# A change to a kernel

A Trainium2 kernel in Tile. Each change is traced through the code before it is run; then its result is given, and at the end why.

## The inputs

From the reference program:

~~~python
kernel_name = 'mk_xattn_seq_d2_seqx_r4_39c4d2'
~~~

The reference program's inputs, by name, type and shape:

~~~text
x: float32 [16, 128, 512]
ctx_2048: float32 [16, 128, 512]
L0_xattn_ln1_w: float32 [512]
L0_xattn_ln1_b: float32 [512]
L0_xattn_ln2_w: float32 [512]
L0_xattn_ln2_b: float32 [512]
L0_xattn_maa_x: float32 [512]
L0_xattn_maa_w1: float32 [512, 160]
L0_xattn_maa_w2: float32 [5, 32, 512]
L0_xattn_maa_stack: float32 [1, 5, 512]
L0_xattn_time_decay: float32 [512]
L0_xattn_td_w1: float32 [512, 64]
L0_xattn_td_w2: float32 [64, 512]
L0_xattn_u: float32 [32, 16, 1]
L0_xattn_Wr: float32 [512, 512]
L0_xattn_Wk: float32 [512, 512]
L0_xattn_Wv: float32 [512, 512]
L0_xattn_Wg: float32 [512, 512]
L0_xattn_Wo: float32 [512, 512]
L0_xattn_gn_w: float32 [512]
L0_xattn_gn_b: float32 [512]
L0_xattn_ffn_maa_k: float32 [512]
L0_xattn_ffn_maa_r: float32 [512]
L0_xattn_Wfk: float32 [512, 512]
L0_xattn_Wfr: float32 [512, 512]
L0_xattn_Wfv: float32 [512, 512]
L1_xattn_Wn: float32 [128, 128]
L1_xattn_bn: float32 [128]
L1_xattn_Wm: float32 [128, 128]
L1_xattn_bm: float32 [128]
L1_xattn_Wl: float32 [128, 128]
L1_xattn_bl: float32 [128]
L1_xattn_Wo: float32 [128, 128]
L1_xattn_bo: float32 [128]
~~~

## The kernel

This version passes the check below.

~~~python
from contextlib import ExitStack, nullcontext
import concourse.bass as bass
import concourse.tile as tile
from concourse import mybir
from concourse._compat import with_exitstack
FP = mybir.dt.float32
FPR = mybir.dt.float32r
I32 = mybir.dt.int32
AF = mybir.ActivationFunctionType
ALU = mybir.AluOpType
AX = mybir.AxisListType
B, L, E, H, S = 16, 128, 512, 32, 16
EPS = 1e-5
(V_LN1W, V_LN1B, V_MAAX, V_TD, V_U, V_GNW, V_GNB, V_LN2W, V_LN2B, V_FMK, V_FMR) = range(11)
NV = 11
n = 2
G = B // n
NT = n * L
PRO = (1, 2, 4, 8, 16)
LEV = (4, 8, 16)
WOFF = {2: 0, 4: 64, 8: 96, 16: 112, 32: 120}
OFF = [0, 1, 2, 3, 4, 4]
ORDER = [3, 4, 2, 1, 0, 5]
DLY = [-0.2, 0.2, 0.0, 0.4, 0.8, 0.4]
EARLY = {0: [0, 1], 1: [2, 3], 2: [4, 5, 6, 7]}
LASTX = 2
@with_exitstack
def rwkv_xattn_kernel(ctx: ExitStack, tc: tile.TileContext, a: dict, out: bass.AP):
    nc = tc.nc
    const = ctx.enter_context(tc.tile_pool(name="const", bufs=1))
    small = ctx.enter_context(tc.tile_pool(name="small", bufs=4))
    ps = ctx.enter_context(tc.tile_pool(name="ps", bufs=1, space=bass.MemoryType.PSUM))
    dr = ctx.enter_context(tc.tile_pool(name="dr", bufs=2, space=bass.MemoryType.DRAM))
    sb = ctx.enter_context(tc.tile_pool(name="sb", bufs=2))
    sb1 = ctx.enter_context(tc.tile_pool(name="sb1", bufs=1))
    xpool = ctx.enter_context(tc.tile_pool(name="xp", bufs=2))
    PSB = dict(bx=2, c=2, lv=2, ls=1, la=1)
    def T(tag, g=None, last=None):
        if g == G - 1 and last:
            tag = last
        return dict(tag=tag, bufs=PSB[tag])
    def load(name, shape, dt=FP):
        t = const.tile(shape, dt, name=name)
        nc.sync.dma_start(out=t, in_=a[name])
        return t
    def loadx(g):
        x = xpool.tile([128, n, 512], FP, name="x")
        nc.sync.dma_start(out=x, in_=a["x"][n * g : n * g + n].rearrange("b t e -> t b e"))
        return [x[:, b] for b in range(n)]
    def loadxn(g):
        t = [sb.tile([128, 512], FP, name="xn") for _ in range(n)]
        for b in range(n):
            nc.sync.dma_start(out=t[b], in_=a["x"][n * g + b])
        return t
    x0 = loadxn(0)
    vec = load("vec", [128, NV, 4])
    ident = load("ident", [128, 128])
    st = load("st", [128, 2, 4, B])
    w1 = load("maa_w1", [128, 4, 160])
    LATE = dict(td_w1=[128, 4, 64], td_w2=[128, 512], l1w=[128, 4, 128], l1b=[128, 4], emat=[128, 32], bdm=[128, 8, 16],
                lvm=[128, 3, 16], dgm=[128, 32])
    late = {k: const.tile(v, I32 if k in ("lvm", "dgm") else FP, name=k) for k, v in LATE.items()}
    td1, td2, l1w, l1b, emat, bdm, lvm, dgm = late.values()
    WnT, WmT, Wl, WoT = (l1w[:, i, :] for i in range(4))
    wcT = const.tile([128, 128], FP, name="wcT")
    cb = const.tile([128, 1], FP, name="cb")
    def load_late():
        for k in late:
            nc.sync.dma_start(out=late[k], in_=a[k])
        nc.vector.tensor_scalar(vec[:, V_GNW : V_GNB + 1, :], vec[:, V_GNW : V_GNB + 1, :], 0.5, None, ALU.mult)
        pc = ps.tile([128, 512], FP, name="pc", **T("ls"))
        nc.tensor.matmul(pc[:, 0:128], lhsT=Wl, rhs=WoT, start=True, stop=True)
        nc.tensor.matmul(pc[:, 128:129], lhsT=WoT, rhs=l1b[:, 2:3], start=True, stop=True)
        nc.vector.tensor_copy(wcT, pc[:, 0:128])
        nc.vector.tensor_tensor(cb, pc[:, 128:129], l1b[:, 3:4], ALU.add)
    mhalf = const.tile([128, 1], FP, name="mhalf")
    nc.gpsimd.memset(mhalf, -0.5)
    halft = const.tile([128, 1], FP, name="halft")
    nc.gpsimd.memset(halft, 0.5)
    stk = [const.tile([98, 5, 256], FPR, name=f"sk{i}") for i in range(2)]
    KX = const.tile([128, 4 * n, 8, 64], FP, name="KX")
    VX = const.tile([128, 4, 4, 128], FP, name="VX")
    AM = const.tile([128, n, 32, 32], FP, name="AM")
    PP = const.tile([128, 4, 516], FP, name="PP")
    def clear():
        for sk in stk:
            nc.gpsimd.memset(sk[96:98].bitcast(FP), 1.0)
        nc.gpsimd.memset(PP.rearrange("p a f -> p (a f)"), 0.0)
        nc.gpsimd.memset(KX.rearrange("p a h s -> p (a h s)"), 0.0)
        nc.gpsimd.memset(VX.rearrange("p c q f -> p (c q f)"), 0.0)
        nc.gpsimd.memset(AM.rearrange("p b h s -> p (b h s)"), 0.0)
    D = {}
    def rownorm(dst, xap, tag, how, ssum=None):
        sm = lambda nm, w=1: small.tile([128, w], FP, name=nm, tag=tag + nm)
        rs, nb = sm("rs"), sm("nb")
        lin = lambda o, i, scale, bias: nc.vector.tensor_scalar(o, i, scale, bias, ALU.mult, ALU.add)
        if how == "dve":
            st6, mv = sm("st6", 6), sm("mv", 2)
            nc.vector.bn_stats(st6, xap)
            nc.vector.bn_aggr(mv, st6)
            lin(nb, mv[:, 0:1], -1.0, 0.0)
            lin(rs, mv[:, 1:2], 1.0, EPS)
        else:
            if ssum is None:
                ssum = sm("su")
                nc.scalar.activation(dst, xap, AF.Identity, accum_out=ssum)
            lin(nb, ssum, -1.0 / E, 0.0)
            sq = sm("sq")
            nc.scalar.activation(dst, xap, AF.Square, bias=nb, accum_out=sq)
            lin(rs, sq, 1.0 / E, EPS)
        D["pow"] = nc.gpsimd.tensor_tensor(rs, rs, mhalf[:, 0:1], ALU.pow).ins
        nc.vector.tensor_tensor(nb, nb, rs, ALU.mult)
        nc.scalar.activation(dst, xap, AF.Identity, bias=nb, scale=rs)
    def axpb(dst, x, vi, y):
        for cc in range(4):
            nc.vector.scalar_tensor_tensor(dst[:, cc], x[:, cc], vec[:, vi, cc : cc + 1], y[:, cc], ALU.mult, ALU.add)
    w2s = const.tile([98, 5, 512], FPR, name="w2s")
    def stack_w2():
        a2 = a["maa_w2"].rearrange("p f e -> p (f e)")
        ws = w2s.rearrange("p f e -> p (f e)")
        for i in range(3):
            c = slice(1024 * i, min(1024 * i + 1024, 2560))
            w2 = sb.tile([128, 1024], FP, name="w2", tag="wb")[:, 0 : c.stop - c.start]
            for r in range(3):
                nc.sync.dma_start(out=w2[32 * r : 32 * r + 32], in_=a2[:, c])
            nc.vector.tensor_copy(ws[0:96, c], w2[0:96])
            nc.vector.tensor_tensor(ws[32:64, c], w2[32:64], ws[32:64, c].bitcast(FP), ALU.subtract)
        ms = sb.tile([128, 1024], FP, name="ms", tag="wb")[0:5]
        nc.sync.dma_start(out=ms[:, 0:512], in_=a["maa_stack"].rearrange("p f e -> (p f) e"))
        msh = sb.tile([128, 512], FPR, name="msh", tag="wb")[0:5]
        nc.vector.tensor_copy(msh, ms[:, 0:512])
        msl = sb.tile([128, 512], FPR, name="msl", tag="wc")[0:5]
        nc.vector.tensor_tensor(msl, ms[:, 0:512], msh.bitcast(FP), ALU.subtract)
        msD = dr.tile([2, 5, 512], FP, name="msD", bufs=1)
        nc.sync.dma_start(out=msD[0], in_=msh.bitcast(FP))
        nc.sync.dma_start(out=msD[1], in_=msl.bitcast(FP))
        nc.sync.dma_start(out=w2s[96:98].bitcast(FP), in_=msD)
    wvc = dr.tile([2, 128, 2, 512], FP, name="wvc", bufs=1)
    def center_wv():
        for m2 in range(2):
            wvs = sb.tile([128, 2, 512], FP, name="wvs", tag="wb")
            nc.sync.dma_start(out=wvs, in_=a["Wv"][m2])
            wv = wvs.rearrange("p m (h j) -> p (m h) j", j=16)
            mj = small.tile([128, 64], FP, name="mj", bufs=1)
            nc.vector.tensor_reduce(mj, wv, AX.X, ALU.add)
            nc.vector.tensor_scalar(mj, mj, 1.0 / S, None, ALU.mult)
            nc.vector.tensor_tensor(wv, wv, mj[:, :, None].to_broadcast([128, 64, 16]), ALU.subtract)
            nc.sync.dma_start(out=wvc[m2], in_=wvs)
    JORD = [0, 3, 1, 2, 4]
    def norm_T(xs, sidx, vw, vb, g, xT, how, ssum):
        xn = []
        for b in range(n):
            t = xs[b] if how == "dve" else sb.tile([128, 512], FP, name="xn")
            rownorm(t, xs[b], "ln", how, ssum[b])
            xn.append(t)
        nc.gpsimd.tensor_copy(xT[:, :, :, 0], st[:, sidx, :, n * g : n * g + n])
        for c0 in range(0, 4, 2):
            pt = ps.tile([128, 2, n, 128], FP, name="pt", **T("c"))
            for c in range(2):
                for b in range(n):
                    nc.tensor.transpose(pt[:, c, b], xn[b][:, 128 * (c0 + c) : 128 * (c0 + c) + 128], ident)
            for c in range(2):
                cc = c0 + c
                nc.scalar.activation(xT[:, cc, :, 1:129], pt[:, c], AF.Identity,
                                     bias=vec[:, vb, cc : cc + 1], scale=vec[:, vw, cc : cc + 1])
    def wpair(nm, m2):
        late = nm in ("Wo", "Wfk", "Wfr", "Wfv")
        t = sb.tile([128, 2, 512], FP, name="wb", tag="wc" if late else "wb", bufs=2)
        nc.sync.dma_start(out=t, in_=wvc[m2] if nm == "Wv" else a[nm][m2])
        return t
    def proj(nm, xm, m2):
        pj = ps.tile([128, 2, NT], FP, name="pj", **T("bx"))
        wb = wpair(nm, m2).rearrange("p m (c f) -> p m c f", c=4)
        for m in range(2):
            for cc in range(4):
                nc.tensor.matmul(pj[:, m], lhsT=wb[:, m, cc, :], rhs=xm[:, cc], start=cc == 0, stop=cc == 3)
        return pj.rearrange("p c (b t) -> p c b t", b=n)
    def stageB(g):
        D.setdefault(g, {})
        yield
        x = x0 if g == 0 else loadxn(g)
        xaT = sb.tile([128, 4, n, 129], FP, name="xaT")
        norm_T(x, 1, V_LN1W, V_LN1B, g, xaT, "dve", (None, None))
        yield
        sx = sb.tile([128, 4, n, 128], FP, name="sx")
        nc.vector.tensor_tensor(sx, xaT[:, :, :, 0:128], xaT[:, :, :, 1:129], ALU.subtract)
        xq = sb1.tile([128, 4, n, 128], FP, name="xq", tag="gt")
        axpb(xq, sx, V_MAAX, xaT[:, :, :, 1:129])
        if g == 0:
            with tc.issue_after(D["pow"]):
                clear()
            stack_w2()
            load_late()
        p1 = ps.tile([128, 2, NT], FP, name="p1", **T("c"))
        for cc in range(4):
            nc.tensor.matmul(p1[:, 0], lhsT=w1[:, cc, 0:128], rhs=xq[:, cc], start=cc == 0, stop=cc == 3)
        for cc in range(4):
            for q in range(4):
                nc.tensor.matmul(p1[32 * q : 32 * q + 32, 1, 0:64], lhsT=w1[:, cc, 128:160],
                                 rhs=xq[:, cc, q // 2, 64 * (q % 2) : 64 * (q % 2) + 64], start=cc == 0, stop=cc == 3)
        hl = sb1.tile([128, 2, 2, NT], FPR, name="thhl", tag="gt")
        th = sb.tile([128, 2, NT], FP, name="th", tag="xn")
        for k, f in enumerate((NT, 64)):
            nc.scalar.activation(th[:, k, 0:f], p1[:, k, 0:f], AF.Tanh)
            nc.scalar.copy(hl[:, 0, k, 0:f], th[:, k, 0:f])
            nc.vector.tensor_tensor(hl[:, 1, k, 0:f], th[:, k, 0:f], hl[:, 0, k, 0:f].bitcast(FP), ALU.subtract)
        sk = stk[g % 2]
        for i, j in enumerate(JORD):
            for q in range(4 if j == 4 else 1):
                src, c = (slice(32 * q, 32 * q + 32), slice(64 * q, 64 * q + 64)) if j == 4 else (slice(32 * j, 32 * j + 32), slice(0, NT))
                o = slice(0, c.stop - c.start)
                nc.vector.tensor_copy(sk[0:32, j, c], hl[src, 0, j // 4, o])
                nc.scalar.copy(sk[32:64, j, c], hl[src, 0, j // 4, o])
                (nc.vector.tensor_copy if (i + q) % 2 else nc.scalar.copy)(sk[64:96, j, c], hl[src, 1, j // 4, o])
        D[g].update(xaT=xaT, sx=sx)
        if g == 0:
            center_wv()
        yield
    def stageB2(g):
        d = D[g]
        xaT, sx, sk = d["xaT"], d["sx"], stk[g % 2]
        mixed = {}
        def mix(j):
            t = mixed.pop(j) if j in mixed else mix_(j)
            i = JORD.index(j)
            if i < 4:
                mixed[JORD[i + 1]] = mix_(JORD[i + 1])
            return t
        def mix_(j):
            xm = sb.tile([128, 4, n, 128], FP, name="xm", tag="xm")
            for c2 in range(2):
                px = ps.tile([128, 2, NT], FP, name="px", **T("bx"))
                for c in range(2):
                    cc = 2 * c2 + c
                    nc.tensor.matmul(px[:, c], lhsT=w2s[:, j, 128 * cc : 128 * cc + 128], rhs=sk[:, j],
                                     start=True, stop=True)
                sl = slice(2 * c2, 2 * c2 + 2)
                nc.vector.tensor_tensor(xm[:, sl], px.rearrange("p c (b t) -> p c b t", b=n), sx[:, sl], ALU.mult)
                nc.vector.tensor_tensor(xm[:, sl], xm[:, sl], xaT[:, sl, :, 1:129], ALU.add)
            return xm
        def do_w():
            xm = mix(1)
            pd = ps.tile([128, L], FP, name="pd", **T("bx"))
            for cc in range(4):
                for b in range(n):
                    nc.tensor.matmul(pd[64 * b : 64 * b + 64], lhsT=td1[:, cc, :], rhs=xm[:, cc, b], start=cc == 0,
                                     stop=cc == 3)
            dt = sb1.tile([128, L], FP, name="dt")
            nc.scalar.activation(dt, pd, AF.Tanh)
            w = sb1.tile([128, 4, n, 128], FP, name="w")
            pw = [ps.tile([128, 4, L], FP, name="pw", **T("bx")) for _ in range(n)]
            for m in range(4):
                for b in range(n):
                    f = slice(64 * b, 64 * b + 64)
                    nc.tensor.matmul(pw[b][:, m], lhsT=td2[f, 128 * m : 128 * m + 128], rhs=dt[f], start=True, stop=True)
            for m in range(4):
                for b in range(n):
                    nc.scalar.activation(w[:, m, b], pw[b][:, m], AF.Exp, bias=vec[:, V_TD, m : m + 1])
            nc.scalar.activation(w, w, AF.Exp, scale=-1.0)
            d["w"] = w
        def chan(nm, j, name):
            xm = mix(j)
            t = sb.tile([128, 4, n, 128], FP, name=name)
            for m2 in range(2):
                nc.scalar.copy(t[:, 2 * m2 : 2 * m2 + 2], proj(nm, xm, m2))
            d[name] = t
        def do_v():
            xm = mix(2)
            wbs = [wpair("Wv", m2) for m2 in range(2)]
            vt = sb.tile([128, n, 512], FP, name="vt")
            for b in range(n):
                pv = ps.tile([128, 512], FP, name="pv", **T("bx"))
                for m in range(4):
                    nc.tensor.matmul(pv, lhsT=xm[:, m, b], rhs=wbs[m // 2][:, m % 2], start=m == 0, stop=m == 3)
                nc.scalar.copy(vt[:, b], pv)
            d["vt"] = vt
            vD = d["vD"] = dr.tile([128, n, 512], FP, name="vD")
            nc.sync.dma_start(out=vD, in_=vt)
        def do_g():
            xm = mix(4)
            gt = sb1.tile([128, 4, n, 128], FP, name="gt", tag="gt")
            for m2 in range(2):
                pj4 = proj("Wg", xm, m2)
                sl = slice(2 * m2, 2 * m2 + 2)
                nc.scalar.activation(gt[:, sl], pj4, AF.Tanh, scale=0.5)
                nc.vector.scalar_tensor_tensor(gt[:, sl], gt[:, sl], 1.0, pj4, ALU.add, ALU.mult)
            gD = dr.tile([128, 4, n, 128], FP, name="gD", bufs=4)
            d["last"] = nc.sync.dma_start(out=gD, in_=gt)
            d["gD"] = gD
        for j in JORD:
            (lambda: chan("Wk", 0, "k"), do_w, do_v, lambda: chan("Wr", 3, "r"), do_g)[j]()
            yield
    def stageR(g):
        d = D[g]
        k, r, w, vt = d["k"], d["r"], d["w"], d["vt"]
        wl = sb1.tile([128, 4 * n, 124], FP, name="wl")
        src = w.rearrange("p c b t -> p (c b) t")
        for m in PRO:
            v = src.rearrange("p a (k s) -> p a k s", s=2)
            dst = wl[:, :, WOFF[2 * m] : WOFF[2 * m] + 64 // m]
            nc.vector.tensor_tensor(dst, v[:, :, :, 0], v[:, :, :, 1], ALU.mult)
            src = dst
        kf, rf = (t.rearrange("p c b t -> p (c b) t") for t in (k, r))
        s0 = sb1.tile([128, n, 4, 16], FP, name="s0")
        nc.sync.dma_start(out=s0.rearrange("p b c j -> p (b c j)"), in_=a["s0"][g])
        sm = small.tile([128, n, 4], FP, name="sm")
        nc.vector.tensor_reduce(sm, s0, AX.X, ALU.add)
        nc.vector.tensor_scalar(sm, sm, 1.0 / S, None, ALU.mult)
        nc.vector.tensor_tensor(s0, s0, sm[:, :, :, None].to_broadcast([128, n, 4, 16]), ALU.subtract)
        dg = PP.rearrange("p a (s q) -> p a s q", s=4)
        four = lambda t, b, o, k: t[:, :, b].rearrange("p a (q s) -> p a s q", s=4)[:, :, o : o + k]
        ru = sb1.tile([128, 4, n, 128], FP, name="ru", tag="at")
        for cc in range(4):
            nc.scalar.activation(ru[:, cc], r[:, cc], AF.Identity, scale=vec[:, V_U, cc : cc + 1])
        def pairs(b):
            tt = lambda o, x, y: nc.vector.tensor_tensor(o, x, y, ALU.mult)
            tt(dg[:, :, :, 0:128:4], four(ru, b, 0, 4), four(k, b, 0, 4))
            tt(dg[:, :, 0:3, 1:129:4], four(r, b, 1, 3), four(k, b, 0, 3))
            kw = sb1.tile([128, 4, 2, 32], FP, name="kw")
            tt(kw, four(k, b, 0, 2), four(w, b, 1, 2))
            tt(dg[:, :, 0:2, 2:129:4], four(r, b, 2, 2), kw)
            tt(kw[:, :, 0], kw[:, :, 0], w[:, :, b, 2:128:4])
            tt(dg[:, :, 0, 3:129:4], r[:, :, b, 3:128:4], kw[:, :, 0])
            pq = ps.tile([128, 512], FP, name="pq", **T("lv"))
            for cc in range(4):
                nc.tensor.matmul(pq[32 * cc : 32 * cc + 32], lhsT=emat, rhs=PP[:, cc, 0:512], start=True, stop=True)
            pc = sb1.tile([128, 512], FP, name="pc4", tag="kt")
            nc.scalar.copy(pc, pq)
            p4 = ps.tile([128, 4, 4, 32], FP, name="p4", **T("lv"))
            for q in range(4):
                nc.tensor.transpose(p4[:, q].rearrange("p c h -> p (c h)"), pc[:, 128 * q : 128 * q + 128], ident)
            for cc in range(4):
                nc.vector.copy_predicated(
                    AM[:, b, 8 * cc : 8 * cc + 8].rearrange("p h (q s) -> p h q s", s=4),
                    dgm.rearrange("p (q s) -> p q s", s=4)[:, None].to_broadcast([128, 8, 8, 4]),
                    p4[:, :, cc, 0:8].rearrange("p s h -> p h s")[:, :, None].to_broadcast([128, 8, 8, 4]))
        def expand(li):
            m = LEV[li]
            ks = sb1.tile([128, 4 * n, 64], FP, name="ks", tag="sq")
            nc.scalar.copy(ks.rearrange("p a (q m) -> p a q m", m=m),
                           kf.rearrange("p a (q s m) -> p a q s m", s=2, m=m)[:, :, :, 0])
            for h in range(8):
                p = slice(16 * h, 16 * h + 16)
                nc.sync.dma_start(out=KX[p, :, h], in_=ks[p])
        def wblock(m, half):
            if m == 1:
                return w.rearrange("p c b (q s) -> p (c b) q s", s=2)[:, :, :, half : half + 1]
            v = wl[:, :, WOFF[m] : WOFF[m] + 128 // m].rearrange("p a (q s) -> p a q s", s=2)[:, :, :, half : half + 1]
            return v if m == 1 else v.to_broadcast([128, 4 * n, 64 // m, m])
        def decay(t, m, half):
            v = t.rearrange("p a (q s m) -> p a q s m", s=2, m=m)[:, :, :, half]
            nc.vector.tensor_tensor(v, v, wblock(m, 1 - half), ALU.mult)
        for b in range(n):
            pairs(b)
            yield
        decay(kf, 1, 0)
        decay(kf, 2, 0)
        expand(0)
        decay(kf, 4, 0)
        decay(rf, 1, 1)
        decay(rf, 2, 1)
        yield
        for li, m in enumerate(LEV):
            pl = []
            for b in range(n):
                t = ps.tile([128, 512], FP, name="pl", **T("lv"))
                pl.append(t)
                for cc in range(4):
                    for c in range(4):
                        cs = slice(32 * c, 32 * c + 32)
                        nc.tensor.matmul(t[cs, 128 * cc : 128 * cc + 128], lhsT=r[:, cc, b, cs],
                                         rhs=KX[:, n * cc + b, :, 16 * c : 16 * c + 16], start=True, stop=True)
            yield
            for b in range(n):
                nc.vector.copy_predicated(
                    AM[:, b].rearrange("p h (q s m) -> p h q s m", s=2, m=m)[:, :, :, 0],
                    lvm[:, li].rearrange("p (q m) -> p q m", m=m)[:, None].to_broadcast([128, 32, 16 // m, m]),
                    pl[b].rearrange("p (h q m) -> p h q m", h=32, m=m))
            decay(rf, m, 1)
            if li < 2:
                expand(li + 1)
                decay(kf, 2 * m, 0)
            yield
        y = sb1.tile([128, n, 512], FP, name="y")
        var = small.tile([128, n, 32], FP, name="var", bufs=2)
        for b in range(n):
            for q in range(4):
                nc.sync.dma_start(out=VX[32 * q : 32 * q + 32, :, q],
                                  in_=d["vD"][:, b, 128 * q : 128 * q + 128].rearrange("(c s) f -> s c f", s=32))
            pk = ps.tile([128, 512], FP, name="pk", **T("lv"))
            for cc in range(4):
                nc.tensor.transpose(pk[:, 128 * cc : 128 * cc + 128], k[:, cc, b], ident)
            kt = sb1.tile([128, 512], FP, name="kt")
            nc.scalar.copy(kt, pk)
            Sx = sb1.tile([128, 4, 4, 8, 16], FP, name="Sx")
            Sc = s0[:, b, :, None, :].to_broadcast([128, 4, 4, 16])
            def spread(c, src):
                o = Sx[:, c].rearrange("p m (a q) j -> p m a (q j)", a=2)
                nc.vector.tensor_tensor(o, src, bdm.rearrange("p (a q) j -> p a (q j)", a=2)[:, None].to_broadcast([128, 4, 2, 64]), ALU.mult)
            nc.vector.tensor_tensor(Sx[:, 0], s0[:, b, :, None, :].to_broadcast([128, 4, 8, 16]),
                                    bdm[:, None].to_broadcast([128, 4, 8, 16]), ALU.mult)
            vb = vt[:, b].rearrange("p (q x j) -> p x q j", q=4, x=8)
            yield
            pu = [ps.tile([128, 4, 4, 16], FP, name="pu", **T("lv")) for _ in range(2)]
            def gains(cs_):
                for cc in range(4):
                    for hf in range(2):
                        f = slice(64 * hf, 64 * hf + 64)
                        for c in cs_:
                            cs = slice(32 * c, 32 * c + 32)
                            nc.tensor.matmul(pu[c][f, cc], lhsT=kt[cs, 128 * cc + 64 * hf : 128 * cc + 64 * hf + 64],
                                             rhs=vb[cs, 2 * cc + hf], start=True, stop=True)
            gains((0, 1))
            yield
            for c in range(3):
                wc = wl.rearrange("p (c b) s -> p c b s", b=n)[:, :, b, WOFF[32] + c]
                Sn = sb.tile([128, 4, 4, 16], FP, name="Sn")
                nc.vector.tensor_tensor(Sn, Sc, wc[:, :, None, None].to_broadcast([128, 4, 4, 16]), ALU.mult)
                nc.vector.tensor_tensor(Sn, Sn, pu[c], ALU.add)
                if c == 0:
                    pu.append(ps.tile([128, 4, 4, 16], FP, name="pu", **T("lv")))
                    gains((2,))
                spread(c + 1, Sn.rearrange("p m q j -> p m (q j)")[:, :, None].to_broadcast([128, 4, 2, 64]))
                Sc = Sn
                yield
            at = sb1.tile([128, 8, 128], FP, name="at")
            for x4 in range(2):
                pa = ps.tile([128, 4, 128], FP, name="pa", **T("lv"))
                for x in range(4):
                    nc.tensor.transpose(pa[:, x], AM[:, b, 4 * (4 * x4 + x) : 4 * (4 * x4 + x) + 4].rearrange("p h s -> p (h s)"), ident)
                nc.scalar.copy(at[:, 4 * x4 : 4 * x4 + 4], pa)
            yield
            po = ps.tile([128, 512], FP, name="po", **T("lv"))
            for cc in range(4):
                for c in range(4):
                    cs = slice(32 * c, 32 * c + 32)
                    nc.tensor.matmul(po[cs, 128 * cc : 128 * cc + 128], lhsT=r[:, cc, b, cs],
                                     rhs=Sx[:, c, cc].rearrange("p h j -> p (h j)"), start=True, stop=True)
                for x in (2 * cc, 2 * cc + 1):
                    for c in range(4):
                        cs = slice(32 * c, 32 * c + 32)
                        nc.tensor.matmul(po[cs, 64 * x : 64 * x + 64], lhsT=at[:, x, cs],
                                         rhs=VX[:, c, :, 16 * x : 16 * x + 16], start=False, stop=True,
                                         skip_group_check=True)
            yield
            nc.scalar.copy(y[:, b], po)
            sq = sb1.tile([128, 512], FP, name="sq")
            nc.scalar.activation(sq, y[:, b], AF.Square)
            nc.vector.tensor_reduce(var[:, b], sq.rearrange("p (h j) -> p h j", j=16), AX.X, ALU.add)
            yield
        v, t, rs = (small.tile([128, n, 32], FP, name=q, bufs=2) for q in ("gv", "gt", "gr"))
        nc.vector.tensor_scalar(v, var, 1.0 / S, EPS, ALU.mult, ALU.add)
        nc.vector.tensor_scalar(t.bitcast(I32), v.bitcast(I32), 1, None, ALU.logical_shift_right)
        nc.vector.tensor_scalar(rs.bitcast(I32), t.bitcast(I32), -1, 0x5F3759DF, ALU.mult, ALU.add)
        for _ in range(4):
            nc.vector.tensor_tensor(t, rs, rs, ALU.mult)
            nc.vector.scalar_tensor_tensor(t, t, -0.5, v, ALU.mult, ALU.mult)
            nc.vector.scalar_tensor_tensor(rs, t, 1.5, rs, ALU.add, ALU.mult)
        y4 = y.rearrange("p b (h j) -> p (b h) j", j=16)
        nc.vector.tensor_tensor(y4, y4, rs.rearrange("p b h -> p (b h)")[:, :, None].to_broadcast([128, n * 32, 16]), ALU.mult)
        d["y"] = y
        yield
    def behind(g):
        return tc.issue_after(D[g]["last"].ins) if g < G else nullcontext()
    def stageC(g):
        d = D[g]
        with behind(g + 1):
            x = d["x"] = loadx(g)
            wo = [wpair("Wo", m2) for m2 in range(2)]
        d["ssum"] = [None, None]
        yT = sb1.tile([128, 4, n, 128], FP, name="yT")
        gt = sb1.tile([128, 4, n, 128], FP, name="gt2", tag="xk2")
        nc.sync.dma_start(out=gt, in_=d["gD"])
        for b in range(n):
            pt = ps.tile([128, 4, 128], FP, name="py", **T("c"))
            for m in range(4):
                nc.tensor.transpose(pt[:, m], d["y"][:, b, 128 * m : 128 * m + 128], ident)
            for m in range(4):
                nc.scalar.activation(yT[:, m, b], pt[:, m], AF.Identity, bias=vec[:, V_GNB, m : m + 1],
                                     scale=vec[:, V_GNW, m : m + 1])
        nc.vector.tensor_tensor(yT, yT, gt, ALU.mult)
        xcT = sb1.tile([128, 4, n, 129], FP, name="xcT")
        sx2 = sb1.tile([128, 4, n, 128], FP, name="sx2")
        xk2 = sb1.tile([128, 4, n, 128], FP, name="xk2")
        def tokmajor(wname, act, use, wbs=None):
            wbs = wbs or [wpair(wname, m2) for m2 in range(2)]
            for b in range(n):
                pt = ps.tile([128, 512], FP, name="ptk", **T("c"))
                for m in range(4):
                    nc.tensor.matmul(pt, lhsT=act[:, m, b], rhs=wbs[m // 2][:, m % 2], start=m == 0, stop=m == 3)
                use(b, pt)
        def add(b, y, nm):
            su = small.tile([128, 1], FP, name=nm)
            nc.vector.scalar_tensor_tensor(x[b], y, 1.0, x[b], ALU.mult, ALU.add, accum_out=su)
            return su
        ssum = [None, None]
        def use_o(b, p):
            ssum[b] = add(b, p, "su2")
        tokmajor("Wo", yT, use_o, wo)
        yield
        norm_T(x, 0, V_LN2W, V_LN2B, g, xcT, "act", ssum)
        xc = xcT[:, :, :, 1:129]
        nc.vector.tensor_tensor(sx2, xcT[:, :, :, 0:128], xc, ALU.subtract)
        axpb(xk2, sx2, V_FMK, xc)
        axpb(sx2, sx2, V_FMR, xc)
        yield
        kk = sb1.tile([128, 4, n, 128], FP, name="kk", tag="yT")
        for m2 in range(2):
            pj = ps.tile([128, 2, NT], FP, name="pj", **T("c"))
            wb = wpair("Wfk", m2).rearrange("p m (c f) -> p m c f", c=4)
            for m in range(2):
                for cc in range(4):
                    nc.tensor.matmul(pj[:, m], lhsT=wb[:, m, cc, :], rhs=xk2[:, cc], start=cc == 0, stop=cc == 3)
            q = kk[:, 2 * m2 : 2 * m2 + 2]
            nc.scalar.activation(q, pj.rearrange("p c (b t) -> p c b t", b=n), AF.Relu)
            nc.scalar.activation(q, q, AF.Square)
        yield
        def use_r(b, p):
            t = sx2[:, :, b]
            nc.scalar.activation(t, p.rearrange("p (c t) -> p c t", c=4), AF.Tanh, scale=0.5)
            nc.scalar.activation(t, t, AF.Identity, scale=0.5, bias=halft)
        tokmajor("Wfr", sx2, use_r)
        yield
        def use_f(b, p):
            r = sx2[:, :, b]
            nc.vector.tensor_tensor(r, r, p.rearrange("p (c t) -> p c t", c=4), ALU.mult)
            xv = x[b].rearrange("p (c t) -> p c t", c=4)
            su = small.tile([128, 1], FP, name="su3")
            nc.vector.scalar_tensor_tensor(xv, r, 1.0, xv, ALU.mult, ALU.add, accum_out=su)
            d["ssum"][b] = su
        tokmajor("Wfv", kk, use_f)
        yield
    def inorm(xap, tag, how, ssum=None, tile_=dict(tag="l1n", bufs=1)):
        xn = sb.tile([128, 512], FP, name="l1n", **tile_)
        rownorm(xn, xap, tag, how, ssum)
        return xn
    def context(g, b):
        i = b % 2
        xs = sb1.tile([128, 512], FP, name="xs", tag=("yT", "xk2")[i])
        nc.sync.dma_start(out=xs, in_=a["ctx"][n * g + b])
        xsn = inorm(xs, "xs", "dve", None, dict(tag="e", bufs=2))
        mv = sb1.tile([128, 1024], FP, name="MVe", tag=("xcT", "sx2")[i])
        pm = ps.tile([128, 512], FP, name="pm", **T("ls"))
        nc.tensor.matmul(pm, lhsT=WmT, rhs=xsn, start=True, stop=True)
        nc.scalar.activation(mv[:, 0:512], pm, AF.Identity, bias=l1b[:, 1:2])
        pV = ps.tile([128, 512], FP, name="pV", **T("la"))
        for sc in range(4):
            sl = slice(128 * sc, 128 * sc + 128)
            nc.tensor.matmul(pV[:, sl], lhsT=xs[:, sl], rhs=wcT, start=True, stop=True)
        nc.scalar.copy(mv[:, 512:1024], pV)
        mvD = dr.tile([128, 1024], FP, name="mvD", bufs=16)
        nc.sync.dma_start(out=mvD, in_=mv)
        D.setdefault(g, {}).setdefault("mvD", []).append(mvD)
    def stageE(gs):
        for g in gs:
            for b in range(n):
                context(g, b)
                yield
    def stageX(g):
        d = D[g]
        d["MV"] = []
        for b in range(n):
            if g == G - 1:
                mv = sb.tile([128, 1024], FP, name="MVl", tag="xm")
            else:
                mv = sb.tile([128, 1024], FP, name="MV")
            with behind(g + 2):
                nc.sync.dma_start(out=mv, in_=d["mvD"][b])
            d["MV"].append(mv)
            yield
    def stageLb(g, b):
        d = D[g]
        xb = d["x"][b]
        mv = d["MV"][b]
        Mm, Vc = mv[:, 0:512], mv[:, 512:1024].rearrange("p (c t) -> p c t", c=4)
        xh = inorm(xb, "xh", "act", d["ssum"][b])
        pn = ps.tile([128, 512], FP, name="pn", **T("ls", g, ("lv", "bx")[b]))
        nc.tensor.matmul(pn, lhsT=WnT, rhs=xh, start=True, stop=True)
        Mn = sb.tile([128, 512], FP, name="Mn")
        nc.scalar.activation(Mn, pn, AF.Identity, bias=l1b[:, 0:1])
        for tt in range(4):
            tsl = slice(128 * tt, 128 * tt + 128)
            pS = ps.tile([128, 512], FP, name="pS", **T("ls", g, ("c", "lv")[b]))
            nc.tensor.matmul(pS, lhsT=Mn[:, tsl], rhs=Mm, start=True, stop=True)
            nm = small.tile([128, 3], FP, name="nm")
            nc.vector.tensor_reduce(nm[:, 0:1], pS, AX.X, ALU.max, negate=True)
            e = sb.tile([128, 512], FP, name="e")
            nc.scalar.activation(e, pS, AF.Exp, bias=nm[:, 0:1], accum_out=nm[:, 1:2])
            nc.vector.reciprocal(nm[:, 2:3], nm[:, 1:2])
            nc.scalar.activation(e, e, AF.Identity, scale=nm[:, 2:3])
            pA = ps.tile([128, 4, 128], FP, name="pA", **T("la", g, ("ls", "la")[b]))
            for sc in range(4):
                nc.tensor.transpose(pA[:, sc], e[:, 128 * sc : 128 * sc + 128], ident)
            AT = sb1.tile([128, 4, 128], FP, name="AT")
            nc.scalar.copy(AT, pA)
            pO = ps.tile([128, 128], FP, name="pO", **T("la", g, ("lv", "bx")[b]))
            for sc in range(4):
                nc.tensor.matmul(pO, lhsT=Vc[:, sc], rhs=AT[:, sc], start=sc == 0, stop=sc == 3)
            nc.vector.scalar_tensor_tensor(xb[:, tsl], pO, cb, xb[:, tsl], ALU.add, ALU.add)
            yield
        nc.sync.dma_start(out=out[n * g + b], in_=xb)
        yield
    def stageL(g):
        gens = [stageLb(g, b) for b in range(n)]
        while gens:
            for q in list(gens):
                try:
                    next(q)
                except StopIteration:
                    gens.remove(q)
            yield
    def interleave(streams):
        live = [[0, cnt, gen, dl, key] for gen, cnt, dl, key in streams]
        while live:
            live.sort(key=lambda s: s[3] + s[0] / s[1])
            s = next(s for s in live if all((q, s[4][1]) in done for q in NEED[s[4][0]]))
            try:
                next(s[2])
                s[0] += 1
            except StopIteration:
                live.remove(s)
                done.add(s[4])
    ST = [(stageB, 3), (stageB2, 5), (stageR, 30), (stageC, 5), (stageL, 6), (stageX, 2)]
    NEED = [(), (0,), (1,), (2,), (3, 5), (), ()]
    done = set()
    def step_of(k, g):
        if k == 5 and g == G - 1:
            return g + LASTX
        return g + OFF[k]
    for step in range(G + max(OFF)):
        streams = []
        for k in ORDER:
            for g in range(G):
                if step_of(k, g) == step:
                    streams.append((ST[k][0](g), ST[k][1], DLY[k], (k, g)))
        if step in EARLY:
            gs = EARLY[step]
            streams.append((stageE(gs), 2 * len(gs), 1, (6, step)))
        interleave(streams)
def _prep(np, inp):
    f = lambda nm: np.asarray(inp[nm])
    def rows(w):
        return w.reshape(4, 128, -1).transpose(1, 0, 2)
    def pairs(w):
        return w.reshape(2, 2, 128, 512).transpose(0, 2, 1, 3)
    def blocks(w):
        return pairs(w.reshape(4, 128, 4, 128).transpose(2, 1, 0, 3).reshape(4, 128, 512))
    L0 = lambda nm: f("L0_xattn_" + nm)
    L1 = lambda nm: f("L1_xattn_" + nm)
    r = {}
    r["x"] = f("x")
    ctx = f("ctx_2048")
    r["ctx"] = ctx
    for nm in ("Wk", "Wr", "Wg", "Wfk"):
        r[nm] = blocks(L0(nm).T)
    r["Wv"] = pairs(L0("Wv").T.reshape(512, 8, 4, 16).transpose(0, 2, 1, 3).reshape(512, 512))
    for nm in ("Wo", "Wfr", "Wfv"):
        r[nm] = pairs(L0(nm).T)
    r["maa_w1"] = rows(L0("maa_w1"))
    r["td_w1"] = rows(L0("td_w1"))
    r["td_w2"] = np.concatenate([L0("td_w2")] * 2)
    r["maa_w2"] = L0("maa_w2").transpose(1, 0, 2)
    r["maa_stack"] = L0("maa_stack").reshape(1, 5, 512)
    vs = [L0("ln1_w"), L0("ln1_b"), L0("maa_x"), L0("time_decay"), L0("u").reshape(512), L0("gn_w"),
          L0("gn_b"), L0("ln2_w"), L0("ln2_b"), L0("ffn_maa_k"), L0("ffn_maa_r")]
    r["vec"] = np.stack(vs).reshape(NV, 4, 128).transpose(2, 0, 1)
    r["st"] = ctx[:, 0:2].reshape(B, 2, 4, 128).transpose(3, 1, 2, 0)
    s0 = ctx[:, 2:18].reshape(G, n, 4, 8, 16, 16)
    r["s0"] = s0.transpose(0, 3, 4, 1, 2, 5).reshape(G, 128, n * 64)
    r["l1w"] = np.stack([L1("Wn").T, L1("Wm").T, L1("Wl"), L1("Wo").T], axis=1)
    r["l1b"] = np.stack([L1("bn"), L1("bm"), L1("bl"), L1("bo")], axis=1)
    r["ident"] = np.eye(128, dtype=np.float32)
    p = np.arange(128)
    r["emat"] = (p[:, None] // 16 == np.arange(32)).astype(np.float32)
    r["bdm"] = np.repeat(r["emat"][:, 0:8, None], 16, 2)
    t = p % 32
    q = np.arange(16)
    lv = []
    for m in LEV:
        s = q // m * 2 * m + q % m
        lv.append((t[:, None] // (2 * m) == s // (2 * m)) & (t[:, None] % (2 * m) >= m))
    r["lvm"] = np.stack(lv, 1).astype(np.int32)
    r["dgm"] = (t[:, None] // 4 == np.arange(32) // 4).astype(np.int32)
    return {k: np.ascontiguousarray(v) for k, v in r.items()}
def kernel(**inputs):
    import numpy as _np
    import concourse.bacc as _bacc
    import concourse.tile as _tile
    from concourse import mybir as _mybir
    from concourse.bass_utils import run_bass_kernel_spmd as _run
    nc = _bacc.Bacc("TRN2", target_bir_lowering=False, num_devices=1, dynamic_dma_scratch_size=1024)
    arrays, args = {}, {}
    for name, v in _prep(_np, inputs).items():
        arrays[f"in_{name}_dram"] = v
        args[name] = nc.dram_tensor(f"in_{name}_dram", v.shape, _mybir.dt.from_np(v.dtype), kind="ExternalInput").ap()
    o = nc.dram_tensor("out_0_dram", (B, L, E), FP, kind="ExternalOutput").ap()
    with _tile.TileContext(nc, schedule_with_timeline_sim=True) as tc:
        rwkv_xattn_kernel(tc, args, o)
    r = _run(nc, [arrays], core_ids=[0])
    return r.results[0]["out_0_dram"]
~~~

## The check

Each version is built for the chip and then run in the instruction-level simulator with its race detector on. The run must end, and the outputs must be finite and agree with the reference within bounds. A version can fail by a data race, a semaphore race, a deadlock, NaN or inf, wrong values, a read of memory that it has not written, or a refusal by the build. The simulator fills memory that was never written with NaN and refuses most reads of bytes that still belong to an earlier tile. Tile gives a tile its slot at its first write; tiles of one tag take their slots in the order in which the code first writes them, while other ready work may be reordered; a deadlock over slots is found when the kernel is built.

## Change 1, to the kernel above

~~~diff
--- before.py
+++ after.py
@@ -57,20 +57,32 @@
     ident = load("ident", [128, 128])
     st = load("st", [128, 2, 4, B])
     w1 = load("maa_w1", [128, 4, 160])
-    LATE = dict(td_w1=[128, 4, 64], td_w2=[128, 512], l1w=[128, 4, 128], l1b=[128, 4], emat=[128, 32], bdm=[128, 8, 16],
+    LATE = dict(td_w1=[128, 4, 64], td_w2=[128, 512], l1b=[128, 4], emat=[128, 32], bdm=[128, 8, 16],
                 lvm=[128, 3, 16], dgm=[128, 32])
     late = {k: const.tile(v, I32 if k in ("lvm", "dgm") else FP, name=k) for k, v in LATE.items()}
-    td1, td2, l1w, l1b, emat, bdm, lvm, dgm = late.values()
-    WnT, WmT, Wl, WoT = (l1w[:, i, :] for i in range(4))
+    td1, td2, l1b, emat, bdm, lvm, dgm = late.values()
+    wq = const.tile([128, 131], FP, name="wq")
+    wqT, q0, vk, kk0 = wq[:, 0:128], wq[:, 128:129], wq[:, 129:130], wq[:, 130:131]
     wcT = const.tile([128, 128], FP, name="wcT")
     cb = const.tile([128, 1], FP, name="cb")
     def load_late():
         for k in late:
             nc.sync.dma_start(out=late[k], in_=a[k])
+        l1w = sb.tile([128, 4, 128], FP, name="l1w", tag="e", bufs=2)
+        nc.sync.dma_start(out=l1w, in_=a["l1w"])
+        Wn, Wm, Wl, WoT = (l1w[:, i, :] for i in range(4))
         nc.vector.tensor_scalar(vec[:, V_GNW : V_GNB + 1, :], vec[:, V_GNW : V_GNB + 1, :], 0.5, None, ALU.mult)
         pc = ps.tile([128, 512], FP, name="pc", **T("ls"))
         nc.tensor.matmul(pc[:, 0:128], lhsT=Wl, rhs=WoT, start=True, stop=True)
         nc.tensor.matmul(pc[:, 128:129], lhsT=WoT, rhs=l1b[:, 2:3], start=True, stop=True)
+        bnr = sb.tile([128, 128], FP, name="bnr", tag="e", bufs=2)
+        nc.vector.tensor_scalar(bnr, ident, 0.0, l1b[:, 0:1], ALU.mult, ALU.add)
+        pq = pc[:, 129:260]
+        nc.tensor.matmul(pq[:, 0:128], lhsT=Wm, rhs=Wn, start=True, stop=True)
+        nc.tensor.matmul(pq[:, 128:129], lhsT=Wn, rhs=l1b[:, 1:2], start=True, stop=True)
+        nc.tensor.matmul(pq[:, 129:130], lhsT=Wm, rhs=l1b[:, 0:1], start=True, stop=True)
+        nc.tensor.matmul(pq[:, 130:131], lhsT=bnr, rhs=l1b[:, 1:2], start=True, stop=True)
+        nc.vector.tensor_copy(wq, pq)
         nc.vector.tensor_copy(wcT, pc[:, 0:128])
         nc.vector.tensor_tensor(cb, pc[:, 128:129], l1b[:, 3:4], ALU.add)
     mhalf = const.tile([128, 1], FP, name="mhalf")
@@ -541,8 +553,8 @@
         xsn = inorm(xs, "xs", "dve", None, dict(tag="e", bufs=2))
         mv = sb1.tile([128, 1024], FP, name="MVe", tag=("xcT", "sx2")[i])
         pm = ps.tile([128, 512], FP, name="pm", **T("ls"))
-        nc.tensor.matmul(pm, lhsT=WmT, rhs=xsn, start=True, stop=True)
-        nc.scalar.activation(mv[:, 0:512], pm, AF.Identity, bias=l1b[:, 1:2])
+        nc.tensor.matmul(pm, lhsT=wqT, rhs=xsn, start=True, stop=True)
+        nc.scalar.activation(mv[:, 0:512], pm, AF.Identity, bias=q0)
         pV = ps.tile([128, 512], FP, name="pV", **T("la"))
         for sc in range(4):
             sl = slice(128 * sc, 128 * sc + 128)
@@ -550,7 +562,14 @@
         nc.scalar.copy(mv[:, 512:1024], pV)
         mvD = dr.tile([128, 1024], FP, name="mvD", bufs=16)
         nc.sync.dma_start(out=mvD, in_=mv)
-        D.setdefault(g, {}).setdefault("mvD", []).append(mvD)
+        pb = ps.tile([128, 4], FP, name="pb", **T("ls"))
+        for sc in range(4):
+            nc.tensor.matmul(pb[:, sc : sc + 1], lhsT=xsn[:, 128 * sc : 128 * sc + 128], rhs=vk, start=True, stop=True)
+        bt = small.tile([128, 4], FP, name="bt")
+        nc.scalar.activation(bt, pb, AF.Identity, bias=kk0)
+        btD = dr.tile([1, 512], FP, name="btD", bufs=16)
+        nc.sync.dma_start(out=btD.rearrange("o (c s) -> s (o c)", c=4), in_=bt)
+        D.setdefault(g, {}).setdefault("mvD", []).append((mvD, btD))
     def stageE(gs):
         for g in gs:
             for b in range(n):
@@ -562,30 +581,29 @@
         for b in range(n):
             if g == G - 1:
                 mv = sb.tile([128, 1024], FP, name="MVl", tag="xm")
+                bb = sb.tile([128, 512], FP, name="BBl", tag="xaT")
             else:
                 mv = sb.tile([128, 1024], FP, name="MV")
+                bb = sb.tile([128, 512], FP, name="BB")
             with behind(g + 2):
-                nc.sync.dma_start(out=mv, in_=d["mvD"][b])
-            d["MV"].append(mv)
+                nc.sync.dma_start(out=mv, in_=d["mvD"][b][0])
+                nc.sync.dma_start(out=bb, in_=d["mvD"][b][1].to_broadcast([128, 512]))
+            d["MV"].append((mv, bb))
             yield
     def stageLb(g, b):
         d = D[g]
         xb = d["x"][b]
-        mv = d["MV"][b]
-        Mm, Vc = mv[:, 0:512], mv[:, 512:1024].rearrange("p (c t) -> p c t", c=4)
+        mv, bb = d["MV"][b]
+        Qm, Vc = mv[:, 0:512], mv[:, 512:1024].rearrange("p (c t) -> p c t", c=4)
         xh = inorm(xb, "xh", "act", d["ssum"][b])
-        pn = ps.tile([128, 512], FP, name="pn", **T("ls", g, ("lv", "bx")[b]))
-        nc.tensor.matmul(pn, lhsT=WnT, rhs=xh, start=True, stop=True)
-        Mn = sb.tile([128, 512], FP, name="Mn")
-        nc.scalar.activation(Mn, pn, AF.Identity, bias=l1b[:, 0:1])
         for tt in range(4):
             tsl = slice(128 * tt, 128 * tt + 128)
             pS = ps.tile([128, 512], FP, name="pS", **T("ls", g, ("c", "lv")[b]))
-            nc.tensor.matmul(pS, lhsT=Mn[:, tsl], rhs=Mm, start=True, stop=True)
+            nc.tensor.matmul(pS, lhsT=xh[:, tsl], rhs=Qm, start=True, stop=True)
             nm = small.tile([128, 3], FP, name="nm")
-            nc.vector.tensor_reduce(nm[:, 0:1], pS, AX.X, ALU.max, negate=True)
             e = sb.tile([128, 512], FP, name="e")
-            nc.scalar.activation(e, pS, AF.Exp, bias=nm[:, 0:1], accum_out=nm[:, 1:2])
+            nc.vector.tensor_tensor_reduce(e, pS, bb, -1.0, 3.4e38, ALU.add, ALU.min, nm[:, 0:1])
+            nc.scalar.activation(e, e, AF.Exp, bias=nm[:, 0:1], scale=-1.0, accum_out=nm[:, 1:2])
             nc.vector.reciprocal(nm[:, 2:3], nm[:, 1:2])
             nc.scalar.activation(e, e, AF.Identity, scale=nm[:, 2:3])
             pA = ps.tile([128, 4, 128], FP, name="pA", **T("la", g, ("ls", "la")[b]))
@@ -667,7 +685,7 @@
     r["st"] = ctx[:, 0:2].reshape(B, 2, 4, 128).transpose(3, 1, 2, 0)
     s0 = ctx[:, 2:18].reshape(G, n, 4, 8, 16, 16)
     r["s0"] = s0.transpose(0, 3, 4, 1, 2, 5).reshape(G, 128, n * 64)
-    r["l1w"] = np.stack([L1("Wn").T, L1("Wm").T, L1("Wl"), L1("Wo").T], axis=1)
+    r["l1w"] = np.stack([L1("Wn"), L1("Wm"), L1("Wl"), L1("Wo").T], axis=1)
     r["l1b"] = np.stack([L1("bn"), L1("bm"), L1("bl"), L1("bo")], axis=1)
     r["ident"] = np.eye(128, dtype=np.float32)
     p = np.arange(128)
~~~

### Trace

1. The diff, hunk by hunk.
 - `LATE` loses `l1w`. A const tile `wq` [128, 131] is added with views `wqT, q0, vk, kk0`.
 - `load_late` puts `l1w` and `bnr` in tag "e" (bufs=2) and adds four matmuls into `pc` columns 129..259 (tag "ls").
 - `context` uses `wqT` and `q0`. It adds `pb` (tag "ls"), `bt` (small) and `btD` (DRAM, bufs=16).
 - `stageX` adds `bb`, in tag "BB" or, for the last g, "xaT".
 - `stageLb` drops `pn` and `Mn`, and `xh` becomes `lhsT` of every `pS`. `tensor_reduce` becomes `tensor_tensor_reduce` over `pS` and `bb`.
 - `_prep` stacks `Wn` and `Wm` untransposed.

2. Algebra. The old score is (Wn xh + bn)^T (Wm xs + bm). It expands to xh^T(Wn^T Wm xs + Wn^T bm) + bn^T Wm xs + bn·bm.
 - `matmul(pq[:, 0:128], lhsT=Wm, rhs=Wn)` gives Wm^T Wn. Used as `lhsT=wqT` it applies Wn^T Wm, which is right.
 - `lhsT=Wn, rhs=l1b[:, 1:2]` gives Wn^T bm = `q0`.
 - `lhsT=Wm, rhs=l1b[:, 0:1]` gives Wm^T bn = `vk`.
 - `bnr` is ident*0 + bn, so each of its columns is bn, and its product with bm is bn·bm on all 128 partitions = `kk0`.
 The algebra closes.

3. `pc` bank. Can a later start clear an earlier result? The columns are 0..127, 128, and 129..259, 260*4 = 1040 B in one 2 KiB bank. Per the Trainium skill's page on PSUM, a first matmul clears written bits, not data, over the bank. No matmul here accumulates onto another, so the data survives until `tensor_copy(wq, pq)` and the two reads after it. Closed.

4. Who writes `wq` before `context` reads it? At step 0 stream B has delay -0.2 and count 3, so its keys are -0.2, 0.13, 0.47 and 0.8. Stream E starts at 1. All four calls of B, `load_late` among them, come before the first `context`. `wq` is written in full (131 columns) by one copy. Closed.

5. Tag "e" in `load_late`. `l1w` takes slot 0 and `bnr` slot 1. Each has its last reader inside `load_late`. The following `xsn` tiles come later in code and wait only on those readers. Sizes: `l1w` is 2048 B, the same as `e`. No cycle here.

6. `pb` and `bt`. `pm` is in "ls" (bufs=1), written by one matmul and read by one activation, and then `pb` takes the slot. `xsn` is read by `pm` and `pb`, both in the same unbroken `context` body. `pb[:, sc]` holds token 128*sc + p. `btD.rearrange("o (c s) -> s (o c)", c=4)` puts (s, c) at 128c + s, which matches. The 16 `btD` tiles fit bufs=16. Closed.

7. `bb`. It holds 2048 B per partition, and the broadcast source is one DRAM row of 512. For the last g, tag "xaT" slots are 4*2*129*4 = 4128 B, so 2048 fits. On space, `Mn` (2 x 2048) is replaced by `BB` (2 x 2048), and `l1w` (2048) by `wq` (524), so there is no net growth. Closed.

8. `tensor_tensor_reduce(e, pS, bb, -1.0, 3.4e38, ALU.add, ALU.min, nm[:, 0:1])`. One operand is in PSUM and one in SBUF. The PSUM page allows at most one PSUM tensor input for VectorE, and there is one. Read as (pS + bb) * -1 with a running min, `nm` is -max, and Exp with `scale=-1.0, bias=nm` gives exp(s - max), as needed. The builder's signature is not printed, so this rests on that reading.

9. Lifetime of `xh`. `inorm` has `tile_=dict(tag="l1n", bufs=1)`, and `xh = inorm(xb, "xh", "act", d["ssum"][b])` uses that default. Before the change the last reader of `xh` was `matmul(pn, lhsT=WnT, rhs=xh)`, before the first yield, and `Mn` with two bufs carried the data across the yields. Now `matmul(pS, lhsT=xh[:, tsl], rhs=Qm)` reads it at tt = 0, 1, 2 and 3, with a `yield` after each. Does one slot suffice?

10. `stageL` by hand: `gens = [stageLb(g, b) for b in range(n)]`, n = 2, one `next` each per round.
 - Round 1, b=0: xh0 takes the only "l1n" slot, and pS(0,0) reads it.
 - Round 1, b=1: xh1 is first written by the Square activation in `rownorm` and needs that slot. It can have it only after all readers of xh0.
 - Round 2, b=0: pS(0,1) reads xh0[:, 128:256].
 - Round 4, b=0: pS(0,3) reads xh0[:, 384:512], its last reader.
 So the first write of xh1 must wait for pS(0,3), which comes three rounds later in code.

11. Can reordering rescue it by running pS(0,1) to pS(0,3) ahead of xh1? For g < 7, `T("ls", g, ...)` leaves `pS` in tag "ls", bufs=1. Tiles of one tag are first written in code order: pS(0,0), pS(1,0), pS(0,1). So pS(0,1) needs pS(1,0) first, pS(1,0) reads xh1, xh1 needs the release of xh0, and that release needs pS(0,1). The cycle is closed.

12. For g = 7 the `pS` tags differ ("c" and "lv"). Tag "e" with two slots still orders e(0,0), e(1,0), e(0,1), and e(1,0) needs pS(1,0), hence xh1. The read pS(0,3) is followed by e(0,3), and pS(0,3) itself waits on its "c" slots: with bufs=2, pS(0,2) needs pS(0,0) released and pS(0,3) needs pS(0,1) released. pS(0,1) is released only after e(0,1), which stands behind e(1,0). The cycle exists there too.

13. Weighing. The values, the bank use, the step-0 order and the space all close. The certain fault is the single "l1n" slot, now held across yields while the other batch's `xh` needs it. It does not depend on timing and first appears at the first `stageL`, g=0. Only a refusal of `tensor_tensor_reduce` while the code is traced could come earlier, and no printed line supports one. The forecast is that the build finds a slot deadlock between `xh` of b=0 and `xh` of b=1.

Verdict before the run: it deadlocks (chance of passing: 3 in 100).

### Result

The version deadlocked.

~~~text
DeadlockException: Deadlock detected!
Tile l1n_3732 (needed by I-3737, InstActivation from kernel.py::121) is waiting for a slot of tag 'l1n' (without tag= or offset=, a tile's tag is its name) of pool 'sb' (bufs=1); all of that tag's slots are held by l1n_3701.
Tile xcT_5411 (needed by I-5613, InstTensorCopy from kernel.py::168) is waiting for a slot of tag 'xcT' (without tag= or offset=, a tile's tag is its name) of pool 'sb1' (bufs=1); all of that tag's slots are held by xcT_4305.
Tile x_4277 (needed by I-4278, InstDMACopy from kernel.py::48) is waiting for a slot of tag 'x' (without tag= or offset=, a tile's tag is its name) of pool 'xp' (bufs=2); all of that tag's slots are held by x_2263, x_3171.
Tile MV_4322 (needed by I-4324, InstDMACopy from kernel.py::589) is waiting for a slot of tag 'MV' (without tag= or offset=, a tile's tag is its name) of pool 'sb' (bufs=2); all of that tag's slots are held by MV_3216, MV_3630.
Tile BB_4323 (needed by I-4325, InstDMACopy from kernel.py::590) is waiting for a slot of tag 'BB' (without tag= or offset=, a tile's tag is its name) of pool 'sb' (bufs=2); all of that tag's slots are held by BB_3217, BB_3631.
Tile p1_4337 (needed by I-4338, InstMatmult from kernel.py::208) is waiting for a slot of tag 'c' of pool 'ps' (bufs=2); all of that tag's slots are held by ptk_4308, ptk_4315.
Tile wb_4740 (needed by I-4741, InstDMACopy from kernel.py::181) is waiting for a slot of tag 'wc' of pool 'sb' (bufs=2); all of that tag's slots are held by wb_4692, wb_4705.
Tile xaT_6219 (needed by I-6242, InstTensorCopy from kernel.py::168) is waiting for a slot of tag 'xaT' (without tag= or offset=, a tile's tag is its name) of pool 'sb' (bufs=2); all of that tag's slots are held by xaT_4007, xaT_5113.
Tile wb_5360 (needed by I-5361, InstDMACopy from kernel.py::181) is waiting for a slot of tag 'wb' (without tag= or offset=, a tile's tag is its name) of pool 'sb' (bufs=2); all of that tag's slots are held by wb_5237, wb_5249.
[cut]
~~~

## Trying a fix

Steps 9 to 11 found this. l1n_3732 is the `xh` of b=1, waiting for the one slot of tag 'l1n' (bufs=1) that l1n_3701, b=0, keeps. Two slots are needed; the shortened lifetimes of `gv`, `gt` and `gr` pay for the second.

~~~diff
--- before.py
+++ after.py
@@ -461,5 +461,5 @@
             nc.vector.tensor_reduce(var[:, b], sq.rearrange("p (h j) -> p h j", j=16), AX.X, ALU.add)
             yield
-        v, t, rs = (small.tile([128, n, 32], FP, name=q, bufs=2) for q in ("gv", "gt", "gr"))
+        v, t, rs = (small.tile([128, n, 32], FP, name=q, bufs=1) for q in ("gv", "gt", "gr"))
         nc.vector.tensor_scalar(v, var, 1.0 / S, EPS, ALU.mult, ALU.add)
         nc.vector.tensor_scalar(t.bitcast(I32), v.bitcast(I32), 1, None, ALU.logical_shift_right)
@@ -543,5 +543,5 @@
         tokmajor("Wfv", kk, use_f)
         yield
-    def inorm(xap, tag, how, ssum=None, tile_=dict(tag="l1n", bufs=1)):
+    def inorm(xap, tag, how, ssum=None, tile_=dict(tag="l1n", bufs=2)):
         xn = sb.tile([128, 512], FP, name="l1n", **tile_)
         rownorm(xn, xap, tag, how, ssum)
~~~

Each batch's `xh` now has its own slot, so `pS` can alternate. Space is the risk: against the passing kernel, `l1w` going (2048), `wq` (544 padded), `bt` (128) and the second `l1n` slot (2048) add 672 B; single `gv`, `gt`, `gr` slots return 768 B. Those three are used within one unbroken stretch of `stageR`, so one slot each adds no cycle. The values of `tensor_tensor_reduce` remain unproved, since the deadlock came first. Chance of passing: 85 in 100.

The patched version passed the check.

The run confirms that the second "l1n" slot ends the deadlock and that the values agree; the patched version was not run on a chip. It cures the fault for the check and keeps the whole change. "shortened lifetimes" is wrong: `gv`, `gt` and `gr` only drop from two slots to one, so each tile of a group's tail must now be released before the next group's tile of that tag is first written. No run tested that hunk alone, so its need is unproven.

## Why change 1 failed

The deciding rule, from the stated check, is that tiles of one tag are first written in code order; a slot is freed only after its tile's last reader. Before the change `pn` read `xh` ahead of the first `yield`, and `Mn`, with two slots, carried the data across the yields, so one "l1n" slot was enough.

On a chip. The build stops while the instructions are being ordered, so no program exists and nothing reaches a chip.

The trace in hindsight. The forecast was right. Steps 9 to 11 decided it, and step 10's first writer, the Square activation, fits the InstActivation in the message. Step 8 rested on a reading of the unprinted signature of `tensor_tensor_reduce`; the patched version keeps that call and passes with right values, which supports that reading, along with the algebra of step 2 and the layout of step 6. Step 12's second cycle at g = 7 was not seen by itself, because the build stopped on the whole kernel; with two "l1n" slots the patched version does not have it.

To carry over. When a change removes an intermediate tile so that its source tile is read directly across yields, recount that tile's slots against the number of generators interleaved, and follow the first-write order of the tags its readers write.
